# A change to a kernel

A Trainium2 kernel in raw Bass. Each change is traced through the code before it is run; then its result is given, and at the end why.

## The inputs

From the reference program:

~~~python
kernel_name = 'mk_decoder_preln_d1_seqx_r4_af1ab0'
~~~

The reference program's inputs, by name, type and shape:

~~~text
x: float32 [2, 512, 1024]
ctx_4096: float32 [2, 1024, 1024]
L0_attn_w_qkv: float32 [1536, 1024]
L0_attn_b_qkv: float32 [1536]
L0_attn_w_o: float32 [1024, 1024]
L0_attn_b_o: float32 [1024]
L0_xattn_x1_scale: float32 [1]
L0_xattn_x1_zp: float32 [1]
L0_xattn_x2_scale: float32 [1]
L0_xattn_x2_zp: float32 [1]
L0_ffn_W_org: float32 [1024, 1024]
L0_ffn_lora_down: float32 [8, 1024, 64]
L0_ffn_lora_up: float32 [8, 64, 1024]
L0_ffn_lora_keys: float32 [8, 128]
L0_ffn_Wq: float32 [128, 1024]
~~~

## The kernel

This version passes the check below. Parts that the changes do not touch are left out, as marked.

~~~python
from contextlib import ExitStack
import concourse.bass as bass
from concourse import mybir
F32 = mybir.dt.float32
F32R = mybir.dt.float32r
BF16 = mybir.dt.bfloat16
I32 = mybir.dt.int32
ALU = mybir.AluOpType
ACT = mybir.ActivationFunctionType
AX_X = mybir.AxisListType.X
P = 128
B, S, D = 2, 512, 1024
HD = 32
NH, NKV = 32, 8
GROUP = NH // NKV
NT = S // P
KD = D // P
CHUNKS = NKV // 2
QW = 2 * GROUP * HD
KW = 2 * HD
CW = QW + 2 * KW
NW = 512
NN = D // NW
# ... lines 24 to 26 left out
KCTX = 1024 // P
EPS = 1e-5
SCALE = HD ** -0.5
ROUTE_SCALE = 128 ** -0.5
MASKED = -1e20
RSQRT_SEED = float(0x5F3759DF)
ROUND = 12582912.0
HALF_RANGE = 128.0
# ... lines 35 to 40 stand in the diff
        self.value = {}
        self.owner = {}
        self.waited = {e: {} for e in self.queue}
    def issue(self, engine, call, after=(), signal=None, by=1):
        for token in after:
            if token is None:
                continue
            name, value = token
            if self.waited[engine].get(name, 0) < value:
                self.waited[engine][name] = value
                self.queue[engine].append(("wait", name, value))
        self.queue[engine].append(("do", call, signal, by))
        if signal is None:
            return None
        assert self.owner.setdefault(signal, engine) == engine
        self.value[signal] = self.value.get(signal, 0) + by
        return signal, self.value[signal]
    def replay(self, engine, handle, semaphores):
        for item in self.queue[engine]:
            if item[0] == "wait":
                handle.wait_ge(semaphores[item[1]], item[2])
            else:
                _, call, signal, by = item
                instruction = call(handle)
                if signal is not None:
                    instruction.then_inc(semaphores[signal], by)
def decoder_layer(nc, x, ctx_kv, w_qkv, b_qkv, w_o, b_o, w_org, lora_down, lora_up, keys, w_q,
                  quant, rope, ident, ident_b, mask_b, out):
    prog = Program()
    with ExitStack() as stack:
        def sb(name, shape, dt=F32):
            return stack.enter_context(nc.sbuf_tensor(name, shape, dt))
        def bank(name):
            return stack.enter_context(nc.psum_tensor(name, [P, 512], F32))
# ... lines 75 to 107 stand in the diff
        inv_scale = sb("inv_scale", [P, 4])
        shift = sb("shift", [P, 4])
        scale12 = sb("scale12", [P, 1])
        row_corr = sb("row_corr", [P, NT])
        stats = sb("stats", [P, 2, 6])
        mean_var = sb("mean_var", [P, 2])
# ... lines 114 to 125 left out
        pv_bank = bank("pv")
        dense_bank = [bank("dense0"), bank("dense1")]
        misc_bank = bank("misc")
        ready = {}
        issue = prog.issue
        def load(dst, src, name):
            ready[name] = issue("sync", lambda e: e.dma_start(dst, src), signal=f"dma_{name}", by=16)
        load(ident_sb[:, :], ident, "ident")
        def load_constants():
            load(rope_sb[:, :, :, :], rope.rearrange("(t p) a j -> p t a j", p=P), "rope")
            load(identb_sb[:, :], ident_b, "identb")
            load(mask_sb[:, :], mask_b, "mask")
# ... lines 138 to 145 stand in the diff
                                                      ALU.mult), signal="v_const")
            ready["quant_sb"] = issue("vector", lambda e: e.tensor_scalar(
                shift[:, :], quant_sb[:, :], -1.0, HALF_RANGE, ALU.mult, ALU.add), signal="v_const")
        pieces = []
        piece_ready = {}
        piece_used = {}
        stage_ready = {}
# ... lines 153 to 161 left out
        def fetch_piece():
            p = at["dma"]
            _, source, width = pieces[p]
# ... lines 165 to 171 left out
        def prepare_piece():
            p = at["prep"]
            kind, _, width = pieces[p]
            raw = stage[:, p % STAGE_SLOTS, 0:width]
            hi, lo = slot_hi(p, 0, width), slot_lo(p, 0, width)
            free = piece_used.get(p - W_SLOTS)
            if kind == "split":
                t = issue("scalar", lambda e: e.activation(hi, raw, ACT.Copy),
                          after=[stage_ready[p], free], signal="a_whi")
                eng = "gpsimd" if p % 3 == 1 else "vector"
# ... lines 182 to 189 stand in the diff
            while True:
                p, q = at["dma"], at["prep"]
                if p < len(pieces) and (p < STAGE_SLOTS or p - STAGE_SLOTS in stage_free):
                    fetch_piece()
                elif q < p and (q < W_SLOTS or q - W_SLOTS in piece_used):
                    prepare_piece()
                else:
                    break
        def quantise(eng, signal, raw, dst, which, after):
            t = issue(eng, lambda e: e.tensor_scalar(raw, raw, inv_scale[:, which:which + 1],
                                                     quant_sb[:, which + 1:which + 2], ALU.mult, ALU.add),
                      after=after, signal=signal)
            t = issue(eng, lambda e: e.tensor_scalar(raw, raw, 0.0, 255.0, ALU.max, ALU.min),
                      after=[t], signal=signal)
            return issue(eng, lambda e: e.tensor_scalar(dst, raw, ROUND, -(ROUND + HALF_RANGE),
                                                        ALU.add, ALU.add), after=[t], signal=signal)
        dense = []
# ... lines 207 to 217 stand in the diff
            t0 = step(lambda e: e.bn_stats(stats[:, 0, :], src[:, 0:512]), after)
            t1 = step(lambda e: e.bn_stats(stats[:, 1, :], src[:, 512:1024]), [t0])
            t = step(lambda e: e.bn_aggr(mean_var[:, :], stats[:, :, :]), [t1])
            t = step(lambda e: e.tensor_scalar(ve, mean_var[:, 1:2], EPS, None, ALU.add), [t])
            t = step(lambda e: e.tensor_scalar(vh, ve, -0.5, None, ALU.mult), [t])
            t = step(lambda e: e.tensor_scalar(ln_i[:, 0:1], ve.bitcast(I32), 1, None,
                                               ALU.logical_shift_right), [t])
            t = step(lambda e: e.tensor_scalar(ln_i[:, 1:2], ln_i[:, 0:1], -1.0, RSQRT_SEED,
                                               ALU.mult, ALU.add), [t])
            guess = ln_i[:, 1:2].bitcast(F32)
            for n in range(3):
# ... lines 229 to 244 stand in the diff
            done = issue("scalar", lambda e: e.activation(hi, src, ACT.Copy), after=[token], signal="a_xt")
            if parts == 2:
                done = issue("vector", lambda e: e.tensor_tensor(lo, src, hi.bitcast(F32), ALU.subtract),
                             after=[done], signal="v_xt")
            return misc_read(done)
        def gemm(count, kts, width, pids, moving_is_weight, act, needs, finish, passes=3, sum_first=False):
            tiles = ([-1] if sum_first else []) + list(range(count))
            for n in tiles:
                for k in range(kts):
                    def fn(n=n, k=k):
                        if k == 0:
                            dense_turn[0] ^= 1
                        turn = dense_turn[0]
# ... lines 258 to 279 left out
                        if n == tiles[-1]:
                            piece_used[p] = token
                            pump()
                        if k == kts - 1:
                            dense_free[turn] = finish(n, dst, token)
                    npass = 1 if n < 0 else passes
# ... lines 286 to 309 stand in the diff
            for dst, u, v in ((re_cos, re, cos), (im_sin, im, sin), (re_sin, re, sin), (im_cos, im, cos)):
                token = issue("gpsimd", lambda e, dst=dst, u=u, v=v: e.tensor_tensor(dst, u, v, ALU.mult),
                              after=[biased, ready["rope"], ready.get("rotated")], signal="g_rope")
            issue("gpsimd", lambda e: e.tensor_tensor(re, re_cos, im_sin, ALU.subtract),
                  after=[token], signal="g_rope")
            ready["rotated"] = issue("gpsimd", lambda e: e.tensor_tensor(im, re_sin, im_cos, ALU.add),
                                     signal="g_rope")
            return ready["rotated"]
        def project(n):
            b, c = divmod(n, CHUNKS)
            buf = n % 2
            pids = [add_piece("split", w_qkv[c, k * P:(k + 1) * P, :], CW) for k in range(KD)]
            last = 2 * (n - 2) + 1
# ... lines 323 to 334 stand in the diff
                ready[("qkv", n, t)] = t_last
                return done
            src_t = act_t[NORM_T[b]]
            gemm(NT, KD, CW, pids, True, lambda t, k, part: src_t[:, part, k, t * P:(t + 1) * P],
                 lambda t, k: [("norm1", b, t)] + (slot_read if k == KD - 1 else []), finish)
        def out_project(b):
            def start():
                prev = [ready[("xres_free", 1, t)] if b == 0 else ready[("stored", 0, t, NN - 1)] for t in range(NT)]
# ... lines 343 to 353 stand in the diff
            dense.append((0, need, start))
            src_t = act_t[ATTN_T[b]]
            for nb in range(NN):
                pids = [add_piece("split", w_o[k * P:(k + 1) * P, nb * NW:(nb + 1) * NW], NW)
                        for k in range(KD)]
                def finish(t, src, token, nb=nb):
                    dst = xres[:, t, nb * NW:(nb + 1) * NW]
# ... lines 361 to 395 stand in the diff
                            misc_bank[:, 0:2], dst[:, 0, k, t * P:(t + 1) * P], ones_r[:, 0:2],
                            start=(k == 0), stop=(k == KD - 1)),
                            after=[ready[("norm2", b, t)], ready["ones"]],
                            signal="t_small" if k == KD - 1 else None)
# ... lines 400 to 405 left out
                    misc_read(a)
                    ready[("row_corr", b, t)] = issue("vector", lambda e: e.tensor_tensor(
                        row_corr[:, t:t + 1], row_corr[:, t:t + 1], shift[:, 3:4], ALU.mult),
                        after=[a], signal="v_small")
# ... lines 410 to 419 stand in the diff
            return (1100, [(f"normed{which}", b, t)], fn)
        def cross_product(b):
            src_t = act_t[FFN_T[b]]
            for nb in range(NN):
                pids = [add_piece("quantise", ctx_kv[b, k * P:(k + 1) * P, nb * NW:(nb + 1) * NW], NW)
                        for k in range(KCTX)]
# ... lines 426 to 452 stand in the diff
                pids = [add_piece("split", w_org[k * P:(k + 1) * P, nb * NW:(nb + 1) * NW], NW)
                        for k in range(KD)]
                def finish(t, src, token, nb=nb):
                    dst = xres[:, t, nb * NW:(nb + 1) * NW]
                    ready[("base", b, t, nb)] = issue(
                        "vector", lambda e: e.tensor_tensor(dst, src[:, :], dst, ALU.add),
                        after=[token, ready[("normed3", b, t)]], signal="v_res")
# ... lines 460 to 465 stand in the diff
                return issue("vector", call, after=after, signal="v_route")
            def mean():
                t = v(lambda e: e.tensor_reduce(mean_t[:, :], tok_sum[:, :, :].rearrange("p t k -> p k t"),
                                                AX_X, ALU.add), [ready[("tok_sum", b, NT - 1)]])
                t = v(lambda e: e.tensor_scalar(mean_t[:, :], mean_t[:, :], 1.0 / S, None, ALU.mult), [t])
# ... lines 471 to 491 left out
            def weigh():
# ... lines 493 to 498 left out
                t = misc_read(issue("scalar", lambda e: e.activation(
                    coef[:, 0, :], misc_bank[:, 0:E], ACT.Exp, bias=soft[:, 1:2], scale=ROUTE_SCALE,
                    accum_out=soft[:, 2:3]), after=[t], signal="a_route"))
# ... lines 502 to 509 left out
            def finish_down(m, src, token):
                hi, lo = lora_t[:, 0, m, :], lora_t[:, 1, m, :]
                c = coef_rows[:, m:m + 1]
                done = issue("scalar", lambda e: e.activation(hi, src[:, :], ACT.Copy, scale=c),
# ... lines 514 to 521 left out
            for nb in range(NN):
                pids = [add_piece("split", lora_up[k * P:(k + 1) * P, nb * NW:(nb + 1) * NW], NW)
                        for k in range(KR)]
                def finish(t, src, token, nb=nb):
                    dst = xres[:, t, nb * NW:(nb + 1) * NW]
                    done = issue("vector", lambda e: e.tensor_tensor(dst, src[:, :], dst, ALU.add),
# ... lines 528 to 532 left out
                gemm(NT, KR, NW, pids, True, lambda t, k, part: lora_t[:, part, k, t * P:(t + 1) * P],
                     lambda t, k: [("lora", b, k)], finish)
        attention = []
        score_free = [None, None]
        probt_free = [None, None]
# ... lines 538 to 544 stand in the diff
            def split(parts, slot, src, heads, layout):
                shape = [P, heads, 2, HD]
                wide = src.rearrange("p (h d) -> p h d", d=HD).unsqueeze(2).to_broadcast(shape)
                if layout == "hlhl":
                    v4 = parts[:, slot, 0:heads, :, :].rearrange("p h (two part) d -> p h two part d", part=2)
                    hi, lo = v4[:, :, :, 0, :], v4[:, :, :, 1, :]
# ... lines 551 to 558 stand in the diff
                if gl == 0:
                    t = split(k_parts, i % 2, qkv[:, buf, i, QW:QW + KW], 2, "hhll")
                    ready[("k_parts", n, i)] = t
                t = split(q_parts, i % 2, qkv[:, buf, i, gl * P:(gl + 1) * P], GROUP, "hlhl")
                ready[("q_parts", gi, i)] = t
            def turn():
                if gl == 0:
                    for h in range(2):
                        token = issue("tensor", lambda e, h=h: e.transpose(
                            misc_bank[:, h * P:(h + 1) * P],
                            k_parts[:, i % 2, h, :, :].rearrange("p a d -> p (a d)"), ident_sb[:, :]),
                            after=[ready[("k_parts", n, i)], misc_free[0], ready["ident"]],
                            signal="t_heads" if h == 1 else None)
                    heads_t_free[("k", i % 2)] = token
                    ready[("k_t", n, i)] = misc_read(issue("vector", lambda e: e.tensor_copy(
                        k_t[:, buf, :, i * P:(i + 1) * P],
                        misc_bank[:, 0:2 * P].rearrange("p (h c) -> p h c", h=2)),
                        after=[token], signal="v_kt"))
                for h in range(GROUP):
                    token = issue("tensor", lambda e, h=h: e.transpose(
                        misc_bank[:, h * P:(h + 1) * P],
                        q_parts[:, i % 2, h, :, :].rearrange("p a d -> p (a d)"), ident_sb[:, :]),
                        after=[ready[("q_parts", gi, i)], misc_free[0], ready["ident"]],
                        signal="t_heads" if h == GROUP - 1 else None)
                heads_t_free[("q", i % 2)] = token
                ready[("q_t", gi, i)] = misc_read(issue("scalar", lambda e: e.activation(
                    q_t[:, :, i * P:(i + 1) * P],
                    misc_bank[:, :].rearrange("p (h c) -> p h c", h=GROUP), ACT.Copy),
                    after=[token], signal="a_qt"))
            return (0, [("qkv", n, i)], prepare), (330, [("q_parts", gi, i)], turn)
        def scores(gi, i, h):
            n, gl = divmod(gi, 2)
            buf, u, length = n % 2, (gi * NT + i) * GROUP + h, (i + 1) * P
            dst, col, s = score_bank[u % 2], i * GROUP + h, u % P_SLOTS
            def fn():
                issue("tensor", lambda e: e.matmul(dst[:, 0:length], q_t[:, h, i * P:length],
                                                   k_t[:, buf, gl, 0:length], start=True, stop=False),
                      after=[ready[("q_t", gi, i)], ready[("k_t", n, i)], score_free[u % 2]])
                t = issue("tensor", lambda e: e.matmul(dst[:, length - P:length], identb_sb[:, :], mask_sb[:, :],
                                                       start=False, stop=True),
                          after=[ready["identb"], ready["mask"]], signal="t_score")
# ... lines 600 to 611 stand in the diff
        def turn_probabilities(gi, i, h):
            u = (gi * NT + i) * GROUP + h
            s, dst, length = u % P_SLOTS, probt_bank[u % 2], (i + 1) * P
            def fn():
                for j in range(i + 1):
                    t = issue("tensor", lambda e, j=j: e.transpose(
                        dst[:, j * P:(j + 1) * P], prob[:, s, j * P:(j + 1) * P], ident_sb[:, :]),
# ... lines 619 to 634 stand in the diff
                    for h in range(GROUP):
                        after = [ready[("probt", gi, i, h)], ready[("biased", n, j)]]
                        if i == 0:
# ... lines 638 to 657 stand in the diff
            dst = act_t[ATTN_T[b]]
            def fn():
                for i in range(NT):
                    t = issue("tensor", lambda e, i=i: e.transpose(
# ... lines 662 to 711 stand in the diff
        project(1)
        project(2)
        def reload_for_batch_1():
            for t in range(NT):
                load_x(1, t, [ready[("xres_free", 0, t)]], ("x", 1, t))
# ... lines 717 to 759 left out
        semaphores = {name: stack.enter_context(nc.semaphore(name)) for name in prog.value}
        block = stack.enter_context(nc.Block())
        @block.sync
        def _(e):
            prog.replay("sync", e, semaphores)
            for name, value in final:
                e.wait_ge(semaphores[name], value)
        @block.scalar
        def _(e):
            prog.replay("scalar", e, semaphores)
        @block.vector
        def _(e):
            prog.replay("vector", e, semaphores)
        @block.gpsimd
        def _(e):
            prog.replay("gpsimd", e, semaphores)
        @block.tensor
        def _(e):
            prog.replay("tensor", e, semaphores)
def kernel(x, ctx_4096, L0_attn_w_qkv, L0_attn_b_qkv, L0_attn_w_o, L0_attn_b_o, L0_xattn_x1_scale,
# ... lines 780 to 787 left out
    for c in range(CHUNKS):
        for h in range(2 * GROUP * c, 2 * GROUP * (c + 1)):
            rows.append(h * HD + halves)
        for g in (2 * c, 2 * c + 1):
            rows.append(D + g * HD + halves)
        for g in (2 * c, 2 * c + 1):
            rows.append(D + NKV * HD + g * HD + np.arange(HD))
    rows = np.concatenate(rows)
    w_qkv = np.asarray(L0_attn_w_qkv)[rows].reshape(CHUNKS, CW, D).transpose(0, 2, 1)
# ... lines 797 to 804 stand in the diff
        "w_o": np.asarray(L0_attn_w_o).T, "b_o": np.asarray(L0_attn_b_o).reshape(1, D),
        "w_org": np.asarray(L0_ffn_W_org).T,
        "lora_down": np.asarray(L0_ffn_lora_down).transpose(1, 0, 2).reshape(D, ER),
        "lora_up": np.asarray(L0_ffn_lora_up).reshape(ER, D),
        "keys": np.asarray(L0_ffn_lora_keys).T, "w_q": np.asarray(L0_ffn_Wq).T,
# ... lines 810 to 816 left out
    for name, a in arrays.items():
        feeds[f"in_{name}"] = np.ascontiguousarray(a)
        args.append(nc.dram_tensor(f"in_{name}", a.shape, mybir.dt.from_np(a.dtype), kind="ExternalInput").ap())
    args.append(nc.dram_tensor("out_y", (B, S, D), F32, kind="ExternalOutput").ap())
# ... lines 821 to 823 left out
~~~

## The check

Each version is built for the chip and then run in the instruction-level simulator with its race detector on. The run must end, and the outputs must be finite and agree with the reference within bounds. A version can fail by a data race, a semaphore race, a deadlock, NaN or inf, wrong values, a read of memory that it has not written, or a refusal by the build. The simulator fills memory that was never written with NaN and refuses most reads of bytes that still belong to an earlier tile. The race detector takes semaphore waits and drains, with what follows from them, as order. Queue order serves between TensorE's matmuls and transposes, except in the row-tile case below; on another engine it does not order a compute instruction's write after an earlier compute instruction's read, whatever the distance. It also counts as data races, when nothing orders them, two engines on one PSUM bank and 32-partition quadrant, reads included; two matmuls from different row tiles of one tiling mode into one bank and quadrant; and two Pool instructions in which different Q7 cores both read or both write the same 16 partitions, the cores being counted from each operand's start partition. A wait on an engine's compute instruction covers its earlier compute instructions. Most reads of SBUF or PSUM bytes last written under another tensor's name are refused, padding included.

## Change 1, to the kernel above

~~~diff
--- before.py
+++ after.py
@@ -35,6 +35,8 @@
 W_SLOTS = 8
 STAGE_SLOTS = 4
 P_SLOTS = 3
+TURN_LAG, VALUE_LAG = 2, 1
+PROBT_SLOTS = 6
 class Program:
     def __init__(self):
         self.queue = {e: [] for e in ("sync", "scalar", "vector", "gpsimd", "tensor")}
@@ -75,33 +77,30 @@
         act_t = [sb(f"act_t{i}", [P, 2, KD, S], F32R) for i in range(3)]
         NORM_T, ATTN_T, FFN_T, LORA_T = (0, 2), (1, 0), (1, 1), (2, 2)
         xres = sb("xres", [P, NT, D])
-        xnorm = sb("xnorm", [P, D])
+        xnorm = sb("xnorm", [P, 2, D])
         w_hi = sb("w_hi", [P, W_SLOTS, NW], F32R)
         w_lo = sb("w_lo", [P, W_SLOTS, NW], F32R)
         stage = sb("stage", [P, STAGE_SLOTS, NW])
         qkv = sb("qkv", [P, 2, NT, CW])
-        bias = sb("bias", [P, 2, CW])
+        bias = sb("bias", [P, CW])
         rope_tmp = sb("rope_tmp", [P, 4, QW // 2])
         q_parts = sb("q_parts", [P, 2, GROUP, 4, HD])
         k_parts = sb("k_parts", [P, 2, 2, 4, HD])
         q_t = sb("q_t", [P, GROUP, S], F32R)
         k_t = sb("k_t", [P, 2, 2, S], F32R)
         prob = sb("prob", [P, P_SLOTS, S])
-        prob_t = sb("prob_t", [P, GROUP, S])
+        prob_t = sb("prob_t", [P, PROBT_SLOTS, S])
         neg_max = sb("neg_max", [P, 2, NT * GROUP])
-        neg_max_s = sb("neg_max_s", [P, 2, NT * GROUP])
         row_sum = sb("row_sum", [P, 2, NT * GROUP])
         inv_sum = sb("inv_sum", [P, NT * GROUP])
         inv_wide = sb("inv_wide", [P, NT, GROUP, HD])
-        inv_t = sb("inv_t", [P, S])
-        attn = sb("attn", [P, S])
-        cross = sb("cross", [P, NW])
-        ctx_sum = sb("ctx_sum", [P, NW])
-        rope_sb = sb("rope_sb", [P, NT, 2, HD // 2])
+        attn = inv_wide[:, :, :, :].rearrange("p i h d -> p (i h d)")
+        ctx_sum = rope_tmp[:, :, :].rearrange("p a c -> p (a c)")
+        rope_sb = sb("rope_sb", [P, NT, 4, HD // 2])
         ident_sb = sb("ident_sb", [P, P])
         identb_sb = sb("identb_sb", [P, P], BF16)
         mask_sb = sb("mask_sb", [P, P], BF16)
-        ones = sb("ones", [P, P])
+        ones = sb("ones", [P, 1])
         ones_r = sb("ones_r", [P, P], F32R)
         keys_sb = sb("keys_sb", [P, E])
         quant_sb = sb("quant_sb", [P, 4])
@@ -138,8 +137,7 @@
             load(keys_sb[:, :], keys, "keys")
             load(quant_sb[:, :], quant.to_broadcast([P, 4]) if quant.shape[0] == 1 else quant, "quant")
             issue("vector", lambda e: e.memset(ones[:, :], 1.0), signal="v_const")
-            ready["ones"] = issue("vector", lambda e: e.tensor_copy(ones_r[:, :], ones[:, :]),
-                                  after=[("v_const", prog.value["v_const"])], signal="v_const")
+            ready["ones"] = issue("vector", lambda e: e.memset(ones_r[:, :], 1.0), signal="v_const")
             issue("vector", lambda e: e.reciprocal(inv_scale[:, :], quant_sb[:, :]),
                   after=[ready["quant"]], signal="v_const")
             issue("vector", lambda e: e.tensor_tensor(scale12[:, :], quant_sb[:, 0:1], quant_sb[:, 2:3],
@@ -182,8 +180,7 @@
                 t = issue(eng, lambda e: e.tensor_tensor(lo, raw, hi.bitcast(F32), ALU.subtract),
                           after=[t, stage_ready[p], free], signal=f"{eng[0]}_wlo")
             else:
-                q = quantise("vector", "v_qctx", raw, hi, 2, [stage_ready[p], free, ready["quant_sb"]])
-                t = q
+                t = quantise("vector", "v_qctx", raw, hi, 2, [stage_ready[p], free, ready["quant_sb"]])
             piece_ready[p] = stage_free[p] = t
             at["prep"] += 1
         def pump():
@@ -207,11 +204,12 @@
         dense_free = [None, None]
         dense_turn = [0]
         misc_free = [None]
-        xnorm_free = [None]
+        xnorm_free = [None, None]
+        turned = [None]
         def misc_read(token):
             misc_free[0] = token
             return token
-        def layer_norm(src, after):
+        def layer_norm(src, dst, after):
             def step(call, after=()):
                 return issue("vector", call, after=after, signal="v_ln")
             ve, vh, y, a = (ln_s[:, i:i + 1] for i in range(4))
@@ -229,16 +227,15 @@
                 g = guess if n == 0 else y
                 t = step(lambda e, g=g: e.scalar_tensor_tensor(a, g, vh, g, ALU.mult, ALU.mult), [t])
                 t = step(lambda e, g=g: e.scalar_tensor_tensor(y, a, 1.5, g, ALU.add, ALU.mult), [t])
-            return step(lambda e: e.tensor_scalar(xnorm[:, :], src, mean_var[:, 0:1], y,
-                                                  ALU.subtract, ALU.mult), [t, xnorm_free[0]])
-        def transpose_out(dst, t, half, normed, parts):
+            return step(lambda e: e.tensor_scalar(dst, src, mean_var[:, 0:1], y,
+                                                  ALU.subtract, ALU.mult), [t])
+        def transpose_out(src_tile, dst, t, half, normed, parts):
             for j in range(4):
                 k = 4 * half + j
                 token = issue("tensor", lambda e, j=j, k=k: e.transpose(
-                    misc_bank[:, j * P:(j + 1) * P], xnorm[:, k * P:(k + 1) * P], ident_sb[:, :]),
+                    misc_bank[:, j * P:(j + 1) * P], src_tile[:, k * P:(k + 1) * P], ident_sb[:, :]),
                     after=[normed, misc_free[0], ready["ident"]], signal="t_xt" if j == 3 else None)
-            if half:
-                xnorm_free[0] = token
+            turned[0] = token
             src = misc_bank[:, :].rearrange("p (k c) -> p k c", k=4)
             hi = dst[:, 0, 4 * half:4 * half + 4, t * P:(t + 1) * P]
             lo = dst[:, 1, 4 * half:4 * half + 4, t * P:(t + 1) * P]
@@ -286,24 +283,28 @@
                     dense.append((npass * (width if moving_is_weight else S) / 2.4,
                                   list(needs(n, k)), fn))
         def norm_inputs(b):
+            def norm(t):
+                ready[("normed1", b, t)] = layer_norm(xres[:, t, :], xres[:, t, :], [ready[("x", b, t)]])
+                pump()
+            def turn(t):
+                for half in range(2):
+                    ready[("norm1", b, t)] = transpose_out(
+                        xres[:, t, :], act_t[NORM_T[b]], t, half, ready[("normed1", b, t)], 2)
+                ready[("xres_free", b, t)] = turned[0]
+                pump()
             for t in range(NT):
-                def fn(t=t):
-                    tile = xres[:, t, :]
-                    loaded = ready[("x", b, t)]
-                    normed = layer_norm(tile, [loaded])
-                    ready[("xres_free", b, t)] = normed
-                    for half in range(2):
-                        ready[("norm1", b, t)] = transpose_out(act_t[NORM_T[b]], t, half, normed, 2)
-                    pump()
-                dense.append((450, [("x", b, t)], fn))
+                dense.append((10, [("x", b, t)], lambda t=t: norm(t)))
+            for t in range(NT):
+                dense.append((900, [("normed1", b, t)], lambda t=t: turn(t)))
         def load_x(b, t, free, key):
             ready[key] = issue("sync", lambda e: e.dma_start(xres[:, t, :], x[b, t * P:(t + 1) * P, :]),
                                after=free, signal=f"dma_x{t}", by=16)
         def rotate(buf, t, first, heads, biased):
             part = qkv[:, buf, t, first:first + heads * HD].rearrange("p (h r j) -> p h r j", r=2, j=HD // 2)
             shape = [P, heads, HD // 2]
-            cos = rope_sb[:, t, 0, :].unsqueeze(1).to_broadcast(shape)
-            sin = rope_sb[:, t, 1, :].unsqueeze(1).to_broadcast(shape)
+            scaled = 2 if first == 0 else 0
+            cos = rope_sb[:, t, scaled, :].unsqueeze(1).to_broadcast(shape)
+            sin = rope_sb[:, t, scaled + 1, :].unsqueeze(1).to_broadcast(shape)
             re, im = part[:, :, 0, :], part[:, :, 1, :]
             re_cos, im_sin, re_sin, im_cos = (
                 rope_tmp[:, i, 0:heads * HD // 2].rearrange("p (h j) -> p h j", h=heads) for i in range(4))
@@ -323,12 +324,12 @@
             slot_read = [("q_parts", last, NT - 1), ("pv", last, NT - 1)] if n >= 2 else []
             def start():
                 ready[("bias", n)] = issue(
-                    "sync", lambda e: e.dma_start(bias[:, buf, :], b_qkv[c:c + 1, :].to_broadcast([P, CW])),
-                    after=[ready.get(("biased", n - 2, NT - 1))], signal=f"dma_bias{buf}", by=16)
+                    "sync", lambda e: e.dma_start(bias[:, :], b_qkv[c:c + 1, :].to_broadcast([P, CW])),
+                    after=[ready.get(("biased", n - 1, NT - 1))], signal="dma_bias", by=16)
             dense.append((0, [], start))
             def finish(t, src, token):
                 dst = qkv[:, buf, t, :]
-                done = issue("vector", lambda e: e.tensor_tensor(dst, src[:, 0:CW], bias[:, buf, :], ALU.add),
+                done = issue("vector", lambda e: e.tensor_tensor(dst, src[:, 0:CW], bias[:, :], ALU.add),
                              after=[token, ready[("bias", n)]] + [ready[x] for x in slot_read], signal="v_qkv")
                 ready[("biased", n, t)] = done
                 t_last = rotate(buf, t, QW, 2, rotate(buf, t, 0, 2 * GROUP, done))
@@ -343,11 +344,11 @@
                 for t in range(NT):
                     free = [prev[t]] + ([ready[("stored", 0, t, 0)]] if b else [])
                     load_x(b, t, free, ("x_again", b, t))
-                bo = issue("sync", lambda e: e.dma_start(xnorm[:, :], b_o.to_broadcast([P, D])),
+                bo = issue("sync", lambda e: e.dma_start(xnorm[:, 0, :], b_o.to_broadcast([P, D])),
                            after=[xnorm_free[0]], signal="dma_bo", by=16)
                 for t in range(NT):
                     ready[("x_bias", b, t)] = issue("gpsimd", lambda e, t=t: e.tensor_tensor(
-                        xres[:, t, :], xres[:, t, :], xnorm[:, :], ALU.add),
+                        xres[:, t, :], xres[:, t, :], xnorm[:, 0, :], ALU.add),
                         after=[bo, ready[("x_again", b, t)]], signal="g_xbias")
                 xnorm_free[0] = ready[("x_bias", b, NT - 1)]
             need = [("xres_free", 1, t) for t in range(NT)] if b == 0 else [("stored", 0, NT - 1, NN - 1)]
@@ -361,35 +362,25 @@
                     done = issue("vector", lambda e: e.tensor_tensor(dst, src[:, :], dst, ALU.add),
                                  after=[token, ready[("x_bias", b, t)]], signal="v_res")
                     if nb == NN - 1:
-                        normed = layer_norm(xres[:, t, :], [done])
-                        normed = quantise("vector", "v_qx", xnorm[:, :], xnorm[:, :], 0,
-                                          [normed, ready["quant_sb"]])
+                        tile = xnorm[:, t % 2, :]
+                        normed = layer_norm(xres[:, t, :], tile, [done, xnorm_free[t % 2]])
+                        normed = quantise("vector", "v_qx", tile, tile, 0, [normed, ready["quant_sb"]])
                         ready[("normed2", b, t)] = normed
                     return done
                 gemm(NT, KD, NW, pids, True, lambda t, k, part: src_t[:, part, k, t * P:(t + 1) * P],
                      lambda t, k: [("attn", b, k)], finish)
-                if nb == NN - 1:
-                    insert_after_tiles(b, 2, KD, NT)
-        def insert_after_tiles(b, which, kts, count):
-            base = len(dense) - kts * count
-            steps = dense[base:]
-            del dense[base:]
-            late = []
-            for i, s in enumerate(steps):
-                dense.append(s)
-                t, k = divmod(i, kts)
-                if k == kts - 1:
-                    late.append((i + kts - 2, t))
-                while late and late[0][0] <= i:
-                    dense.append(transposes_step(b, late.pop(0)[1], which))
-            for _, t in late:
-                dense.append(transposes_step(b, t, which))
+            base = len(dense) - KD * NT
+            for t in range(NT - 1):
+                dense.insert(base + KD * (t + 2) + t, transposes_step(b, t, 2))
         def transposes_step(b, t, which):
             def fn():
                 dst = act_t[FFN_T[b]]
                 normed = ready[(f"normed{which}", b, t)]
+                tile = xnorm[:, t % 2, :]
                 for half in range(2):
-                    ready[(f"norm{which}", b, t)] = transpose_out(dst, t, half, normed, 1 if which == 2 else 2)
+                    ready[(f"norm{which}", b, t)] = transpose_out(tile, dst, t, half, normed,
+                                                                  1 if which == 2 else 2)
+                xnorm_free[t % 2] = turned[0]
                 if which == 2:
                     for k in range(KD):
                         token = issue("tensor", lambda e, k=k: e.matmul(
@@ -410,10 +401,10 @@
                 else:
                     for k in range(KD):
                         token = issue("tensor", lambda e, k=k: e.matmul(
-                            misc_bank[:, k:k + 1], xnorm[:, k * P:(k + 1) * P], ones[:, 0:1],
+                            misc_bank[:, k:k + 1], tile[:, k * P:(k + 1) * P], ones[:, 0:1],
                             start=True, stop=True), after=[normed, misc_free[0]],
                             signal="t_small" if k == KD - 1 else None)
-                    xnorm_free[0] = token
+                    xnorm_free[t % 2] = token
                     ready[("tok_sum", b, t)] = misc_read(issue("vector", lambda e: e.tensor_copy(
                         tok_sum[:, t, :], misc_bank[:, 0:KD]),
                         after=[token, ready.get(("mean", b - 1))], signal="v_small"))
@@ -426,27 +417,27 @@
                 def finish(t, src, token, nb=nb):
                     if t < 0:
                         ready[("ctx_sum", b, nb)] = issue("vector", lambda e: e.tensor_scalar(
-                            ctx_sum[:, :], src[:, :], shift[:, 1:2], None, ALU.mult),
-                            after=[token, ready["quant_sb"], ready.get(("cross_read",))], signal="v_cross")
+                            ctx_sum, src[:, :], shift[:, 1:2], None, ALU.mult),
+                            after=[token, ready["quant_sb"], ready["rotated"], ready.get(("cross_read",))], signal="v_cross")
                         return ready[("ctx_sum", b, nb)]
                     done = issue("vector", lambda e: e.scalar_tensor_tensor(
-                        cross[:, :], src[:, :], row_corr[:, t:t + 1], ctx_sum[:, :], ALU.add, ALU.add),
-                        after=[token, ready[("row_corr", b, t)], ready[("ctx_sum", b, nb)],
-                               ready.get("cross_free")], signal="v_cross")
+                        src[:, :], src[:, :], row_corr[:, t:t + 1], ctx_sum, ALU.add, ALU.add),
+                        after=[token, ready[("row_corr", b, t)], ready[("ctx_sum", b, nb)]], signal="v_cross")
                     ready[("cross_read",)] = done
                     dst = xres[:, t, nb * NW:(nb + 1) * NW]
-                    ready["cross_free"] = ready[("cross", b, t, nb)] = issue(
+                    ready[("cross", b, t, nb)] = issue(
                         "vector", lambda e: e.scalar_tensor_tensor(
-                            dst, cross[:, :], scale12[:, 0:1], dst, ALU.mult, ALU.add),
+                            dst, src[:, :], scale12[:, 0:1], dst, ALU.mult, ALU.add),
                         after=[done], signal="v_cross")
                     if nb == NN - 1:
-                        ready[("normed3", b, t)] = layer_norm(xres[:, t, :], [ready["cross_free"]])
-                    return done
+                        ready[("normed3", b, t)] = layer_norm(xres[:, t, :], xnorm[:, t % 2, :],
+                                                              [ready[("cross", b, t, nb)], xnorm_free[t % 2]])
+                    return ready[("cross", b, t, nb)]
                 gemm(NT, KCTX, NW, pids, True, lambda t, k, part: src_t[:, part, k, t * P:(t + 1) * P],
                      lambda t, k: ["ones"] + ([("norm2", b, t)] if t >= 0 else []),
                      finish, passes=1, sum_first=True)
-                if nb == NN - 1:
-                    insert_after_tiles(b, 3, KCTX, NT)
+                if nb == 0:
+                    dense.insert(len(dense) - KCTX, transposes_step(b, NT - 1, 2))
         def feed_forward(b):
             src_t, lora_t = act_t[FFN_T[b]], act_t[LORA_T[b]]
             for nb in range(NN):
@@ -460,6 +451,10 @@
                     return ready[("base", b, t, nb)]
                 gemm(NT, KD, NW, pids, True, lambda t, k, part: src_t[:, part, k, t * P:(t + 1) * P],
                      lambda t, k: [("norm3", b, t)], finish)
+                if nb == 0:
+                    base = len(dense) - KD * NT
+                    for t in range(NT):
+                        dense.insert(base + (KD + 1) * t, transposes_step(b, t, 3))
             wq_pieces = [add_piece("split", w_q.rearrange("(k p) c -> p k c", p=P)[:, 4 * j:4 * j + 4, :], NW)
                          for j in range(2)]
             def v(call, after=()):
@@ -538,7 +533,6 @@
         prob_free = [None] * P_SLOTS
         heads_t_free = {}
         pv_free = [None]
-        pv_done = [None]
         def build_heads(gi, i):
             n, gl = divmod(gi, 2)
             buf = n % 2
@@ -551,8 +545,8 @@
                 else:
                     hi, lo = parts[:, slot, 0:heads, 0:2, :], parts[:, slot, 0:heads, 2:4, :]
                 name = "q" if layout == "hlhl" else "k"
-                a = issue("gpsimd", lambda e: e.tensor_copy(hi.bitcast(F32R), wide),
-                          after=[ready[("qkv", n, i)], heads_t_free.get((name, slot))], signal="g_split")
+                a = issue("scalar", lambda e: e.activation(hi.bitcast(F32R), wide, ACT.Copy),
+                          after=[ready[("qkv", n, i)], heads_t_free.get((name, slot))], signal="a_split")
                 return issue("gpsimd", lambda e: e.tensor_tensor(lo.bitcast(F32R), wide, hi, ALU.subtract),
                              after=[a], signal="g_split")
             def prepare():
@@ -600,12 +594,9 @@
                 t = issue("vector", lambda e: e.tensor_reduce(
                     neg_max[:, gi % 2, col:col + 1], dst[:, 0:length], AX_X, ALU.max, negate=True),
                     after=[t], signal="v_max")
-                t = issue("gpsimd", lambda e: e.tensor_scalar(
-                    neg_max_s[:, gi % 2, col:col + 1], neg_max[:, gi % 2, col:col + 1], SCALE, None, ALU.mult),
-                    after=[t], signal="g_max")
                 t = issue("scalar", lambda e: e.activation(
-                    prob[:, s, 0:length], dst[:, 0:length], ACT.Exp, bias=neg_max_s[:, gi % 2, col:col + 1],
-                    scale=SCALE, accum_out=row_sum[:, gi % 2, col:col + 1]),
+                    prob[:, s, 0:length], dst[:, 0:length], ACT.Exp, bias=neg_max[:, gi % 2, col:col + 1],
+                    accum_out=row_sum[:, gi % 2, col:col + 1]),
                     after=[t, prob_free[s], ready.get(("inv_sum", gi - 2))], signal="a_exp")
                 ready[("exp", gi, i, h)] = score_free[u % 2] = t
             return ((length + P) / 2.4, [("q_t", gi, i), ("k_t", n, i)], fn)
@@ -619,16 +610,19 @@
                         after=[ready[("exp", gi, i, h)], probt_free[u % 2]],
                         signal="t_probt" if j == i else None)
                 prob_free[s] = t
-                if u % 4 == 3:
-                    t = issue("scalar", lambda e: e.activation(prob_t[:, h, 0:length], dst[:, 0:length], ACT.Copy),
-                              after=[t, pv_done[0]], signal="a_probt")
+                row = prob_t[:, u % PROBT_SLOTS, 0:length]
+                free = ready[("pv", *units[u - PROBT_SLOTS][0:2])] if u >= PROBT_SLOTS else None
+                if u % 4 == 1:
+                    t = issue("scalar", lambda e: e.activation(row, dst[:, 0:length], ACT.Copy),
+                              after=[t, free], signal="a_probt")
                 else:
-                    t = issue("vector", lambda e: e.tensor_copy(prob_t[:, h, 0:length], dst[:, 0:length]),
-                              after=[t, pv_done[0]], signal="v_probt")
+                    t = issue("vector", lambda e: e.tensor_copy(row, dst[:, 0:length]),
+                              after=[t, free], signal="v_probt")
                 ready[("probt", gi, i, h)] = probt_free[u % 2] = t
             return (length / 2.4, [("exp", gi, i, h)], fn)
         def values(gi, i):
             n, gl = divmod(gi, 2)
+            u = (gi * NT + i) * GROUP
             def fn():
                 a = QW + KW + gl * HD
                 for j in range(i + 1):
@@ -638,20 +632,21 @@
                             after.append(pv_free[0])
                         t = issue("tensor", lambda e, j=j, h=h: e.matmul(
                             pv_bank[h * HD:(h + 1) * HD, i * P:(i + 1) * P],
-                            qkv[:, n % 2, j, a:a + HD], prob_t[:, h, j * P:(j + 1) * P],
+                            qkv[:, n % 2, j, a:a + HD],
+                            prob_t[:, (u + h) % PROBT_SLOTS, j * P:(j + 1) * P],
                             start=(j == 0), stop=(j == i)),
                             after=after, signal="t_pv" if (j == i and h == GROUP - 1) else None)
-                pv_done[0] = ready[("pv", gi, i)] = t
+                ready[("pv", gi, i)] = t
             return ((i + 1) * P * 4 / 2.4 * 1.1, [("probt", gi, i, GROUP - 1)], fn)
         def invert_sums(gi):
             def fn():
                 t = issue("vector", lambda e: e.reciprocal(inv_sum[:, :], row_sum[:, gi % 2, :]),
                           after=[ready[("exp", gi, NT - 1, GROUP - 1)], ready.get("inv_wide")], signal="v_inv")
                 ready[("inv_sum", gi)] = t
-                ready["inv_wide"] = issue("gpsimd", lambda e: e.tensor_copy(
+                ready["inv_wide"] = issue("scalar", lambda e: e.activation(
                     inv_wide[:, :, :, :].rearrange("p i h d -> p (i h) d"),
-                    inv_sum[:, :].unsqueeze(2).to_broadcast([P, NT * GROUP, HD])),
-                    after=[t, ready.get("inv_turned")], signal="g_inv")
+                    inv_sum[:, :].unsqueeze(2).to_broadcast([P, NT * GROUP, HD]), ACT.Copy),
+                    after=[t, ready.get("attn_split")], signal="a_wide")
             return (0, [("exp", gi, NT - 1, GROUP - 1)], fn)
         def normalise(gi):
             b, g = divmod(gi, NKV)
@@ -662,50 +657,42 @@
                         misc_bank[:, i * P:(i + 1) * P],
                         inv_wide[:, i, :, :].rearrange("p h d -> p (h d)"), ident_sb[:, :]),
                         after=[ready["inv_wide"], misc_free[0]], signal="t_inv" if i == NT - 1 else None)
-                ready["inv_turned"] = t
-                t = misc_read(issue("scalar", lambda e: e.activation(inv_t[:, :], misc_bank[:, :], ACT.Copy),
-                                    after=[t, ready.get("attn_made")], signal="a_inv"))
-                t = issue("vector", lambda e: e.tensor_tensor(attn[:, :], pv_bank[:, :], inv_t[:, :], ALU.mult),
-                          after=[t, ready[("pv", gi, NT - 1)], ready.get("attn_split")], signal="v_attn")
-                ready["attn_made"] = pv_free[0] = t
-                t = issue("scalar", lambda e: e.activation(dst[:, 0, g, :], attn[:, :], ACT.Copy),
+                t = misc_read(issue("scalar", lambda e: e.activation(attn, misc_bank[:, :], ACT.Copy),
+                                    after=[t], signal="a_inv"))
+                t = issue("vector", lambda e: e.tensor_tensor(attn, pv_bank[:, :], attn, ALU.mult),
+                          after=[t, ready[("pv", gi, NT - 1)]], signal="v_attn")
+                pv_free[0] = t
+                t = issue("scalar", lambda e: e.activation(dst[:, 0, g, :], attn, ACT.Copy),
                           after=[t], signal="a_attn")
                 ready["attn_split"] = ready[("attn", b, g)] = issue(
-                    "gpsimd", lambda e: e.tensor_tensor(dst[:, 1, g, :], attn[:, :],
+                    "gpsimd", lambda e: e.tensor_tensor(dst[:, 1, g, :], attn,
                                                         dst[:, 0, g, :].bitcast(F32), ALU.subtract),
                     after=[t], signal="g_attn")
             return (220, [("pv", gi, NT - 1)], fn)
         groups = B * NKV
+        units = [(gi, i, h) for gi in range(groups) for i in range(NT) for h in range(GROUP)]
         for i in range(NT):
             attention.extend(build_heads(0, i))
-        units = [(gi, i, h) for gi in range(groups) for i in range(NT) for h in range(GROUP)]
-        LAG = 2
-        pending_turn = []
-        for u, (gi, i, h) in enumerate(units + [None] * (LAG + 1)) if False else enumerate(units):
-            attention.append(scores(gi, i, h))
-            if h == 1 and gi + 1 < groups and i > 0:
-                pending_turn.append(build_heads(gi + 1, i - 1))
-                attention.append(pending_turn[-1][0])
-            if h == 3 and pending_turn:
-                attention.append(pending_turn.pop(0)[1])
-            if u >= LAG:
-                pg, pi, ph = units[u - LAG]
-                attention.append(turn_probabilities(pg, pi, ph))
-                if ph == GROUP - 1:
-                    attention.append(values(pg, pi))
-                    if pi == NT - 1:
-                        attention.append(normalise(pg))
-                if ph == GROUP - 2 and pi == NT - 1:
-                    attention.append(invert_sums(pg))
-            if h == GROUP - 1 and i == NT - 1 and gi + 1 < groups:
-                last = build_heads(gi + 1, NT - 1)
-                attention.extend(last)
-        for pg, pi, ph in units[-LAG:]:
-            attention.append(turn_probabilities(pg, pi, ph))
-            if ph == GROUP - 2:
-                attention.append(invert_sums(pg))
-        attention.append(values(groups - 1, NT - 1))
-        attention.append(normalise(groups - 1))
+        for u in range(len(units) + TURN_LAG + VALUE_LAG):
+            if u < len(units):
+                gi, i, h = units[u]
+                attention.append(scores(gi, i, h))
+                if gi + 1 < groups:
+                    if h == 1:
+                        attention.append(build_heads(gi + 1, i)[0])
+                    if h == GROUP - 1:
+                        attention.append(build_heads(gi + 1, i)[1])
+            if 0 <= u - TURN_LAG < len(units):
+                gi, i, h = units[u - TURN_LAG]
+                attention.append(turn_probabilities(gi, i, h))
+                if (i, h) == (NT - 1, GROUP - 2):
+                    attention.append(invert_sums(gi))
+            if u >= TURN_LAG + VALUE_LAG:
+                gi, i, h = units[u - TURN_LAG - VALUE_LAG]
+                if h == GROUP - 1:
+                    attention.append(values(gi, i))
+                    if i == NT - 1:
+                        attention.append(normalise(gi))
         norm_inputs(0)
         project(0)
         lead = len(dense)
@@ -797,8 +784,9 @@
     b_qkv = np.asarray(L0_attn_b_qkv)[rows].reshape(CHUNKS, CW)
     inv_freq = (1.0 / np.float32(10000.0) ** (np.arange(0, HD, 2, dtype=np.float32) / np.float32(HD))).astype(np.float32)
     angle = np.arange(S, dtype=np.float32)[:, None] * inv_freq[None, :]
-    rope = np.zeros((S, 2, HD // 2), np.float32)
+    rope = np.zeros((S, 4, HD // 2), np.float32)
     rope[:, 0], rope[:, 1] = np.cos(angle), np.sin(angle)
+    rope[:, 2:4] = rope[:, 0:2] * np.float32(SCALE)
     mask = np.where(np.tril(np.ones((P, P), bool)), 0.0, MASKED).astype(ml_dtypes.bfloat16)
     arrays = {
         "x": np.asarray(x), "ctx_kv": np.asarray(ctx_4096), "w_qkv": w_qkv, "b_qkv": b_qkv,
~~~

### Trace

1. Hunks in diff order.
 - Constants `TURN_LAG, VALUE_LAG = 2, 1` and `PROBT_SLOTS = 6` are added.
 - Buffers: `xnorm` gets two slots, `bias` one, `prob_t` six. `neg_max_s`, `inv_t` and `cross` go. `attn` becomes a view of `inv_wide`, and `ctx_sum` a view of `rope_tmp`. `rope_sb` has four rows, and `ones` is [P,1].
 - `ones_r` is memset directly, and the quantise branch is renamed.
 - `xnorm_free` has two entries, and `turned` is new. `layer_norm` takes a `dst`, and `transpose_out` a `src_tile`.
 - `norm_inputs` normalises `xres` in place, four norms and then four turns. `rotate` uses scaled rows for q.
 - `project` uses one `bias` buffer and the semaphore `dma_bias`.
 - `out_project` writes `xnorm[:, t % 2, :]`. `insert_after_tiles` is removed, and steps for t=0..2 are inserted by index.
 - `cross_product` works in place in the dense PSUM bank. It inserts step 3 of norm 2 in nb=0 and no norm-3 steps.
 - `feed_forward` inserts the norm-3 steps.
 - The `split` hi part and `inv_wide` move to ScalarE. The SCALE multiply goes, and the attention schedule is rewritten.
 - The host rope gets rows 2:4.

2. Space. Added per partition: `xnorm` 4096, `prob_t` 4096, `rope_sb` 512. Removed: `inv_t`, `attn`, `cross` and `ctx_sum` 8192, `bias` 1536, `ones` 508, `neg_max_s` 128. The total shrinks.

3. Aliases. `rope_tmp` is 4*128 = 512 columns, equal to NW. The ctx_sum write waits on `ready["rotated"]`, the last g_rope. No rotate follows a cross read, since every `project` stands in `dense` ahead of `cross_product(0)`, and the next ctx_sum write waits on `cross_read`. `attn` is 4*4*32 = 512 columns. `a_inv` writes it after `t_inv`, the vector multiply waits on `a_inv`, and the next `a_wide` waits on `attn_split`, which itself waits on `a_attn`. Both views are ordered, and each stays under one tensor name.

4. Does folding SCALE change values? q comes from `rotate(buf, t, 0, ...)`, so `scaled = 2` selects cos and sin times SCALE after the bias add. k has first=QW, so it takes rows 0 and 1. Then `Exp` with bias `neg_max` and unit scale gives exp(s-max). The values agree.

5. Single `bias`: load n waits on `("biased", n - 1, NT - 1)`, issued by the preceding gemm. Vector completion of that add covers tiles 0..2.

6. In-place norms back to back: could `bn_stats` of t=1 overwrite `stats` under `bn_aggr` of t=0? The t=0 step after `bn_aggr` waits for it, so the vector queue has passed that point. `mean_var` is rewritten after a wait on t1, whose count covers the previous final step. `xres_free` is the t_xt of half 1, which covers half 0, so the reload is ordered.

7. `prob_t`: unit u writes slot u%6 after pv of the block holding u-6. For u-6 = 0, the values of block 0 are appended at iteration 6 and the turn of u=6 at iteration 8, so the key exists. The last block, units 252..255 of 256 per batch (508..511 overall), has its values at iteration 514, the final one of 515. `values` reads `(u + h) % PROBT_SLOTS`, the slot that was written.

8. Heads: the `build_heads(gi+1, i)` turn follows scores (gi,i,3). Its `a_qt` write waits on `t_heads`, queued behind those score matmuls, and TensorE completes matmuls in order. The ScalarE hi write waits on `heads_t_free`, and the gpsimd lo waits on it. The q_parts token in `slot_read` therefore covers the ScalarE reads of `qkv` as well.

9. `neg_max` slots: `v_max` waits on t_score, which waited on the exp of u-2, so the older reads of two groups back are finished. The PSUM in-place cross takes one PSUM input and writes 4-byte elements, which the PSUM rules of the Trainium skill allow.

10. xnorm during out_project nb=1. Inserts go to base+16, base+25 and base+34. So the order is finish(0) slot 0, finish(1) slot 1, step 0 frees slot 0, finish(2) slot 0, step 1 frees slot 1, finish(3) slot 1, step 2. Each overwrite follows its reader. In cross nb=0, step 3 lands before tile 3's eight entries and frees slot 1.

11. xnorm during cross nb=1. The tiles are -1,0,1,2,3. finish(0) runs `layer_norm(xres[:, t, :], xnorm[:, t % 2, :], ...)` into slot 0 and finish(1) into slot 1. Then finish(2) writes slot 0 again and finish(3) slot 1 again. Is a norm-3 transpose of tile 0 placed before finish(2)? The old `insert_after_tiles(b, 3, KCTX, NT)` is removed. Its replacement, `dense.insert(base + (KD + 1) * t, transposes_step(b, t, 3))`, is in feed_forward, whose entries follow all of cross_product. No norm-3 step precedes finish(2).

12. What do the waits say? finish(2)'s layer_norm waits on `xnorm_free[0]`, which is still the token of norm-2 step 2. It does not wait for any read of normed3 tile 0. Step (0,3) waits on `normed3` of tile 0, on `misc_free[0]` and on ident. For b=1 all attention is over, since out_project(1) needs every `("attn", b, k)`, so `misc_free[0]` dates from norm-2 step 3, before cross nb=1.

13. Could another TensorE wait order the read after the tile-2 write? Cross tile 3 reuses the dense bank of tile 1 and waits on its cross token, which is before finish(2). Tile 3 uses weights already waited for. The feed_forward weights are waited for only after step (0,3). So the half-0 transposes of step (0,3) read `xnorm[:, 0, 0:512]` with nothing ordering them against VectorE's final normalising write for tile 2.

14. Half 1 waits on the vector lo copy of half 0, queued behind finish(3). That half surely reads tile 2's data in place of tile 0's. Step (1,3) likewise reads tile 3's data. So the values are wrong too, for feed-forward tiles 0 and 1 and for the token sums.

15. The remaining places close: `ones[:, 0:1]` fits [P,1], and tokens always name work issued earlier, so no wait cycle forms. Whether the builder takes a memset to float32r is not something the Trainium skill says, and nothing printed refuses it.

16. Weighing: the two-slot xnorm receives four normed3 tiles before the first is read. The unordered TensorE read against the VectorE write in batch 1 holds on every schedule, since no semaphore links them. Wrong values would show only in the final comparison. The forecast is a data race on `xnorm`, with wrong values behind it.

Verdict before the run: it fails with a data race (chance of passing: 3 in 100).

### Result

The version was refused by the build.

~~~text
AssertionError: memset: ap has dtype dt.float32r, which MEMSET cannot write (the compiler back end fails NEFF generation with NCC_IXCG864, an ISA check); memset a float32 bitcast of the access pattern instead, ap.bitcast(dt.float32), which fills it with the constant's float32 bits (a float32r matmul truncates the low 12 mantissa bits of whatever the tile holds)
  line 757, in decoder_layer: @block.vector
  line 759, in _: prog.replay("vector", e, semaphores)
  line 66, in replay: instruction = call(handle)
  line 140, in <lambda>: ready["ones"] = issue("vector", lambda e: e.memset(ones_r[:, :], 1.0), signal="v_const")
~~~

## Trying a fix

The build says that MEMSET cannot write dt.float32r. Change 1 replaced the `tensor_copy` from `ones` by `e.memset(ones_r[:, :], 1.0)`, and `ones_r` is declared F32R; step 15 took this as accepted. The message's line 140 is that lambda. A float32 view has to be filled instead: 1.0 has zero low mantissa bits, so truncation keeps it. The other printed memset, of `ones`, is float32. Behind the refusal stands the fault of steps 11 to 14: `xnorm` has two slots, but all four `normed3` tiles are written before norm-3 step 0. With two slots and the normalising write inside `finish`, step 0 must precede `finish(2)`, and step 1 must precede `finish(3)`. Placing steps 0 to 2 in the last cross gemm keeps the two slots; more slots would cost space.

~~~diff
--- before.py
+++ after.py
@@ -138,5 +138,5 @@
             load(quant_sb[:, :], quant.to_broadcast([P, 4]) if quant.shape[0] == 1 else quant, "quant")
             issue("vector", lambda e: e.memset(ones[:, :], 1.0), signal="v_const")
-            ready["ones"] = issue("vector", lambda e: e.memset(ones_r[:, :], 1.0), signal="v_const")
+            ready["ones"] = issue("vector", lambda e: e.memset(ones_r[:, :].bitcast(F32), 1.0), signal="v_const")
             issue("vector", lambda e: e.reciprocal(inv_scale[:, :], quant_sb[:, :]),
                   after=[ready["quant"]], signal="v_const")
@@ -439,4 +439,8 @@
                 if nb == 0:
                     dense.insert(len(dense) - KCTX, transposes_step(b, NT - 1, 2))
+                if nb == NN - 1:
+                    base = len(dense) - KCTX * NT
+                    for t in range(NT - 1):
+                        dense.insert(base + KCTX * (t + 2) + t, transposes_step(b, t, 3))
         def feed_forward(b):
             src_t, lora_t = act_t[FFN_T[b]], act_t[LORA_T[b]]
@@ -453,7 +457,5 @@
                      lambda t, k: [("norm3", b, t)], finish)
                 if nb == 0:
-                    base = len(dense) - KD * NT
-                    for t in range(NT):
-                        dense.insert(base + (KD + 1) * t, transposes_step(b, t, 3))
+                    dense.insert(len(dense) - KD, transposes_step(b, NT - 1, 3))
             wq_pieces = [add_piece("split", w_q.rearrange("(k p) c -> p k c", p=P)[:, 4 * j:4 * j + 4, :], NW)
                          for j in range(2)]
~~~

The memset now has a float32 destination. Norm-3 steps go to base+16, base+25 and base+34, so steps 0 and 1 free their slots before tiles 2 and 3 are normalised; step 3 precedes the feed-forward tile that needs it. Each step overwrites only `act_t` columns whose cross matmuls are already queued ahead of its transposes. The space total is unchanged. The remaining risk is another hidden fault in the rewritten attention or in left-out lines. A pass is more likely than not. Chance of passing: 72 in 100.

The patched version passed the check.

The run confirms the float32 bitcast, and no race or wrong value is left with the norm-3 steps moved; no run tested either repair alone, and the patched version was not run on a chip. The patch cures the refusal and, by the code, the `xnorm` overwrite. It gives up one part of the change: norm-3 steps 0 to 2 leave `feed_forward` for the cross product. The two slots stay.

## Why change 1 failed

The rule that decides the case comes from the message; no rule among the printed lines gives it. Before the change, `ones` was filled by memset in F32 and `ones_r` was written by `e.tensor_copy(ones_r[:, :], ones[:, :])`, so the float32r tile was the output of a copy and never of a memset. The assertion fires while the vector queue is replayed, before any simulation, so no race could be reported first.

On a chip. The build refuses this version, so no program exists and nothing reaches a chip.

The trace in hindsight. Step 15 went wrong. It says of "a memset to float32r" that "nothing printed refuses it" and closes there, on the absence of a rule. The printed code gave a warning: the passing kernel filled an F32 tile and copied it into `ones_r`, its only printed memset had an F32 target, and `split` bitcasts its outputs to F32R for a copy and a subtract. That was ground for keeping the suspicion open and ranking it first, as a build refusal precedes any race. The forecast of step 16 and the verdict therefore name the wrong kind of failure: the check reported a refusal and no data race.

Steps 10 to 14 hold by the code, but the failing version was never simulated, so no run showed the race or the wrong values that they describe. The patched version removes the overwrite: norm-3 steps 0 and 1 come before the entries of cross tiles 2 and 3.

Step 7 calls units 252..255 the last "of 256 per batch (508..511 overall)". In fact 16 groups of 16 units give 256 in all, the loop runs 259 trips, and the last block has its values at iteration 258. Its slot argument does not depend on that total.

To carry over. When a change adds or retargets a `memset`, here in place of a copy into a float32r tile, check the dtype of the access pattern MEMSET receives: this builder refuses float32r there and wants a float32 bitcast. Rank an open operand-legality question ahead of any race.
